# A change to a kernel

A Trainium2 kernel in raw Bass. Each change is traced through the code before it is run; then its result is given, and at the end why.

## The inputs

From the reference program:

~~~python
kernel_name = 'mk_macaron_d2_jaxref_r8_58c84e'
~~~

The reference program's inputs, by name, type and shape:

~~~text
L0_attn_x: float32 [32, 256, 128]
L0_attn_W_qkv: float32 [384, 128]
L0_attn_b_qkv: float32 [384]
L0_ffn_router_w: float32 [128, 8]
L0_ffn_w1: float32 [8, 128, 512]
L0_ffn_b1: float32 [8, 512]
L0_ffn_w2: float32 [8, 512, 128]
L0_ffn_b2: float32 [8, 128]
L0_ffn_gamma: float32 [8, 128]
L0_ffn_beta: float32 [8, 128]
L1_attn_w_q: float32 [128, 1024]
L1_attn_w_k: float32 [128, 1024]
L1_attn_w_v: float32 [128, 1024]
L1_attn_w_o: float32 [1024, 128]
L1_attn_rel_bias_table: float32 [32, 16]
L1_ffn_w_gate: float32 [352, 128]
L1_ffn_w_up: float32 [352, 128]
L1_ffn_w_down: float32 [128, 352]
~~~

## The kernel

This version passes the check below. Parts that the changes do not touch are left out, as marked.

~~~python
from contextlib import ExitStack
import numpy as np
import concourse.bass as bass
import concourse.mybir as mybir
F32 = mybir.dt.float32
F16 = mybir.dt.float16
I32 = mybir.dt.int32
U32 = mybir.dt.uint32
ALU = mybir.AluOpType
ACT = mybir.ActivationFunctionType
AX = mybir.AxisListType
P = 128
D = 128
SEQ = 256
BATCH = 32
TOKENS = BATCH * SEQ
TILES = TOKENS // P
GT = 4
GROUPS = TILES // GT
GN = GT * P
SEQ_TILES = SEQ // P
# ... lines 22 to 50 left out
        self.eng, self.sem, self.n = eng, sem, 0
# ... lines 52 to 54 left out
    def link(self, ins):
        self.n += 1
        ins.then_inc(self.sem, 1)
        self.eng.wait_ge(self.sem, self.n)
def rsqrt_guess(v, chain, y, var, t):
    chain.link(v.tensor_scalar(t.bitcast(I32), var.bitcast(I32), 1, None, ALU.logical_shift_right))
    chain.link(v.tensor_scalar(y.bitcast(I32), t.bitcast(I32), -1.0, RSQRT_MAGIC, ALU.mult, ALU.add))
def newton_step(v, chain, y, var, t):
    chain.link(v.scalar_tensor_tensor(t, y, 1.0, y, ALU.mult, ALU.mult))
    chain.link(v.scalar_tensor_tensor(t, t, -0.5, var, ALU.mult, ALU.mult))
    chain.link(v.scalar_tensor_tensor(y, t, 1.5, y, ALU.add, ALU.mult))
def rsqrt(v, chain, y, var, t):
    rsqrt_guess(v, chain, y, var, t)
    for _ in range(NEWTON_STEPS):
        newton_step(v, chain, y, var, t)
class LayerNorm:
    def __init__(self, mem, rows, eps):
        self.rows, self.eps = rows, eps
        self.stats = mem.sb("ln_stats", [P, rows, 6])
        self.mv = mem.sb("ln_mean_var", [P, rows, 2])
        self.var = mem.sb("ln_var", [P, rows])
        self.tmp = mem.sb("ln_tmp", [P, rows])
        self.rstd = mem.sb("ln_rstd", [P, rows])
    PARTS = 2 + NEWTON_STEPS
    def statistics(self, v, chain, x, first_part=0):
        for part in range(first_part, self.PARTS):
            self.statistics_part(v, chain, x, part)
    def statistics_part(self, v, chain, x, part):
        if part == 0:
            for r in range(self.rows):
                ins = v.bn_stats(self.stats[:, r, :], x(r))
            chain.link(ins)
        elif part == 1:
            for r in range(self.rows):
                ins = v.bn_aggr(self.mv[:, r, :], self.stats[:, r, :])
            chain.link(ins)
            chain.link(v.tensor_scalar(self.var[:], self.mv[:, :, 1], self.eps, None, ALU.add))
# ... lines 92 to 97 stand in the diff
            v.bn_stats(self.stats[:, t, :].rearrange("p t s -> p (t s)"), x_res[:, t, :].rearrange("p t d -> p (t d)"))
    def normalise(self, v, z, x):
        for r in range(self.rows):
            ins = v.tensor_scalar(z(r), x(r), self.mv[:, r, 0:1], self.rstd[:, r:r + 1], ALU.subtract, ALU.mult)
        return ins
def loop_groups(eng, first, last, body):
    if last > first:
        with eng.Fori(first, last) as i:
            body(i)
def there(i, n):
    return not isinstance(i, int) or 0 <= i + n < GROUPS
def loop_and_peel(eng, before, behind, body):
    for i in range(before):
        body(i)
    loop_groups(eng, before, GROUPS - behind, body)
    for i in range(GROUPS - behind, GROUPS):
        body(i)
def decay_attention(nc, name, x_res, ident, wqkv_dram, bqk_dram, bv_dram, decay_dram, combine):
    with ExitStack() as stack:
# ... lines 117 to 127 left out
        ln = LayerNorm(m, GT, 1e-5)
        shift = m.sb("shift", [P, GT])
        if combine:
            combine.allocate(m, GROUPS)
# ... lines 132 to 138 left out
        link = m.sem("link")
        stats_ready, z_ready = m.sem("stats_ready"), m.sem("z_ready")
# ... lines 141 to 157 left out
        def _(v):
            chain = Chain(v, link)
            def statistics(i):
                if combine:
                    combine.add(v, i)
                ln.statistics_part(v, chain, lambda r: x_res[:, i * GT + r, :], 0)
                if there(i, -1):
                    v.wait_ge(z_ready, i)
                ln.statistics(v, chain, None, first_part=1)
                v.scalar_tensor_tensor(shift[:], ln.mv[:, :, 0], -1.0, ln.rstd[:], ALU.mult, ALU.mult).then_inc(stats_ready, 1)
            def values(i):
                v.wait_ge(v_done, i + 1)
                v.tensor_tensor(val[:], v_ps[:], bv[:].unsqueeze(1).to_broadcast([P, GT, D]), ALU.add).then_inc(v_ready, 1)
            def body(i):
# ... lines 172 to 175 left out
                if there(i, 3):
                    statistics(i + 3)
                v.wait_ge(o_done, i + 1)
                xg = x_res[:, bass.ds(i * GT, GT), :]
                v.tensor_tensor(xg, o_ps[:], xg, ALU.add).then_inc(o_free, 1)
# ... lines 181 to 184 left out
            for i in range(3):
                statistics(i)
# ... lines 187 to 190 left out
        def _(act):
            def normalise(i):
                act.wait_ge(stats_ready, i + 1)
                if there(i, -1):
                    act.wait_ge(z_turned, i)
                for r in range(GT):
                    ins = act.activation(z[:, r:r + 1, :], x_res[:, bass.ds(i * GT + r, 1), :], ACT.Identity,
                                         bias=shift[:, r:r + 1], scale=ln.rstd[:, r:r + 1])
# ... lines 199 to 280 left out
EXPERTS = 8
# ... lines 282 to 287 left out
BLOCK_ROWS = BLOCK_TILES * P
REGION = TOKENS + BLOCK_ROWS
ROW = D + 1
STEP = 8
STEPS = TILES // STEP
SET = 2
SET_TILES = SET * BLOCK_TILES
# ... lines 295 to 322 left out
def route_tokens(nc, name, x_res, ident, a, w, dram_rows, scattered, stream):
    with ExitStack() as stack:
# ... lines 325 to 331 left out
        before = m.sb("before", [P, P], F16)
        ones = m.sb("ones", [P, P], F16)
        zeros = m.sb("zeros", [P, SPARE_TILES, ROW])
        slots_f32 = m.sb("slots_f32", [P, TILES * TOP_K + SPARE_TILES])
        slots = m.sb("slots", [P, TILES * TOP_K + SPARE_TILES], U32)
# ... lines 337 to 342 left out
        spread = m.sb("spread", [P, TILES])
        tanh = m.sb("tanh", [P, TILES])
        hot = m.sb("hot", [P, TILES, TOP_K, EXPERTS])
# ... lines 346 to 349 left out
        row = m.sb("row", [P, TILES, TOP_K])
        target = [m.sb(f"target{b}", [P, STEP, TOP_K], U32) for b in range(2)]
        tail = m.sb("tail", [1, EXPERTS], I32)
        ln = LayerNorm(m, STEP, 1e-5)
        shift = m.sb("shift", [P, STEP])
        count = m.sb("count", [P, EXPERTS])
        count_int = m.sb("count_int", [P, EXPERTS], I32)
        blocks = m.sb("blocks", [P, EXPERTS])
# ... lines 358 to 362 left out
        slot_of = slots[:, 0:TILES * TOP_K].rearrange("p (t k) -> p t k", k=TOP_K)
# ... lines 364 to 367 left out
        loaded, link = m.sem("loaded"), m.sem("link")
        stats_ready, z_ready, z_turned, zT_ready = m.sem("stats_ready"), m.sem("z_ready"), m.sem("z_turned"), m.sem("zT_ready")
# ... lines 370 to 377 left out
        def step_pairs(eng, pair, behind_first=None):
# ... lines 379 to 383 left out
        def behind(j, s, n):
            return not isinstance(j, int) or 0 <= 2 * j + s + n < STEPS
        @block.sync
        def _(sp):
# ... lines 388 to 406 left out
            for e in range(EXPERTS):
                at = sp.value_load(tail[0:1, e:e + 1], min_val=0, max_val=EXPERTS * REGION - BLOCK_ROWS)
                sp.dma_start(dram_rows[bass.ds(at, BLOCK_ROWS), :].rearrange("(t p) d -> p t d", p=P),
# ... lines 410 to 414 left out
        def _(v):
            chain = Chain(v, link)
            def statistics(i, first):
                if stream and isinstance(i, int) and i % 2 == 0 and i // 2 < STREAM_PARTS:
                    stream.wait_part(v, i // 2)
                ln.statistics_part(v, chain, lambda r: x_res[:, i * STEP + r, :], 0)
                if not first:
                    v.wait_ge(z_ready, i)
                ln.statistics(v, chain, None, first_part=1)
                v.scalar_tensor_tensor(shift[:], ln.mv[:, :, 0], -1.0, ln.rstd[:], ALU.mult, ALU.mult).then_inc(stats_ready, 1)
            def choose(j, s):
# ... lines 426 to 441 left out
                v.tensor_tensor(both[:], hot[:, tiles, 0, :], hot[:, tiles, 1, :], ALU.add).then_inc(both_ready, 1)
                v.wait_ge(counted, i + 1)
                chain.link(v.tensor_tensor(free[:], f_ps[:], taken[:].unsqueeze(1).to_broadcast([P, STEP, EXPERTS]), ALU.add))
                v.tensor_tensor(taken[:], taken[:], n_ps[:], ALU.add)
# ... lines 446 to 448 left out
                chain.link(v.tensor_reduce(row[:, tiles, :], picked[:], AX.X, ALU.add))
                if behind(j, s, -2):
                    v.wait_ge(scattered[s], j * SCATTERS)
                v.tensor_scalar(target[s][:], row[:, tiles, :], 0.0, None, ALU.add)
                v.tensor_copy(z[s][:, :, :, D:ROW].bitcast(U32), slot_of[:, tiles, :].unsqueeze(3)).then_inc(target_ready, 1)
            def pair(j):
                chain.restart()
                if stream and not isinstance(j, int):
                    for n in range(STREAM_PARTS):
                        stream.wait_part(v, n)
                for s in range(2):
                    if behind(j, s, 1):
                        statistics(j * 2 + s + 1, False)
# ... lines 462 to 467 left out
            def tables():
                chain.link(v.tensor_tensor(count[:], taken[:], region_start[:], ALU.subtract))
                chain.link(v.tensor_scalar(count_int[:], count[:], float(BLOCK_ROWS - 1), None, ALU.add))
                chain.link(v.tensor_scalar(count_int[:], count_int[:], BLOCK_ROWS.bit_length() - 1, None, ALU.logical_shift_right))
                chain.link(v.tensor_copy(blocks[:], count_int[:]))
                for e in range(EXPERTS):
                    chain.link(v.tensor_tensor(first_block[:, e + 1:e + 2], first_block[:, e:e + 1], blocks[:, e:e + 1], ALU.add))
                v.memset(offset[:, EXPERTS:EXPERTS + 1], float(EMPTY_START - (BLOCKS - EMPTY_BLOCKS) * BLOCK_ROWS))
                chain.link(v.scalar_tensor_tensor(offset[:, 0:EXPERTS], first_block[:, 0:EXPERTS], -float(BLOCK_ROWS), region_start[:],
                                                  ALU.mult, ALU.add))
# ... lines 478 to 481 left out
                chain.link(v.tensor_reduce(of_block[:, 0, :], reached[:], AX.X, ALU.add))
                chain.link(v.tensor_scalar(w["expert_of"][:, EXPERTS_AHEAD:], of_block[:, 0, :], -1.0, float(EXPERTS - 1), ALU.add, ALU.min))
                chain.link(v.tensor_tensor(reached[:], reached[:], rise[0:1, :].unsqueeze(1).to_broadcast([1, BLOCKS, EXPERTS + 1]),
                                           ALU.mult))
                chain.link(v.tensor_reduce(of_block[:, 1, :], reached[:], AX.X, ALU.add))
                chain.link(v.scalar_tensor_tensor(w["row_of"][:], block_ids[:], float(BLOCK_ROWS), of_block[:, 1, :], ALU.mult, ALU.add))
# ... lines 488 to 490 left out
            statistics(0, True)
# ... lines 492 to 494 left out
            v.tensor_copy(zeros[:, :, D:ROW].bitcast(U32), slots[:, TILES * TOP_K:TILES * TOP_K + SPARE_TILES].unsqueeze(2))
# ... lines 496 to 501 left out
            v.tensor_scalar(w["gate"][:, 0, :], tanh[:], -0.25, 0.25, ALU.mult, ALU.add)
            chain.link(v.tensor_scalar(w["gate"][:, 1, :], tanh[:], 0.25, 0.25, ALU.mult, ALU.add))
        @block.scalar
        def _(act):
            def normalise(j, s):
                i = j * 2 + s
                act.wait_ge(stats_ready, i + 1)
                if behind(j, s, -2):
                    act.wait_ge(scattered[s], j * SCATTERS)
                for r in range(STEP):
                    ins = act.activation(z[s][:, r:r + 1, 0, 0:D], x_res[:, bass.ds(i * STEP + r, 1), :], ACT.Identity,
                                         bias=shift[:, r:r + 1], scale=ln.rstd[:, r:r + 1])
# ... lines 514 to 526 left out
            def keep_high_w1():
                act.wait_ge(weights_loaded, 16 * 5)
                for e in range(EXPERTS):
                    if e > 0:
                        act.wait_ge(w1_ready, 2 * e)
                    act.activation(w["w1_high"][:, e, :, :], w1[:, e, :, :], ACT.Copy, scale=W1_SCALE).then_inc(w1_ready, 1)
            step_pairs(act, pair, keep_high_w1)
            act.wait_ge(spread_ready, STEPS)
            act.activation(tanh[:], spread[:], ACT.Tanh, scale=0.5).then_inc(tanh_ready, 1)
# ... lines 536 to 583 left out
def run_experts(nc, name, ident, w, dram_rows, dram_results, returned):
    with ExitStack() as stack:
# ... lines 586 to 597 left out
        ln = LayerNorm(m, 2 * SET_TILES, 1e-6)
# ... lines 599 to 601 left out
        link, z_turned, high_ready, low_ready = m.sem("link"), m.sem("z_turned"), m.sem("high_ready"), m.sem("low_ready")
# ... lines 603 to 613 left out
        def set_rings(eng, ring, unrolled=1):
# ... lines 615 to 618 left out
        def behind(j, q, n):
            return not isinstance(j, int) or 0 <= RING * j + q + n < SETS
        def early(n, first):
            return isinstance(n, int) and n < first
        def load_values(table, kind, highest):
            _, values = nc.values_load_multi_w_load_instructions(
                table, engines=[kind], min_val=0, max_val=highest,
                skip_runtime_bounds_check_because="counted up from zero in whole blocks and clamped where the table is made")
# ... lines 627 to 632 left out
        def tiles(b):
            return slice(b * BLOCK_TILES, (b + 1) * BLOCK_TILES)
        @block.sync
        def _(sp):
            def load_rows(n, q):
                starts = load_values(w["row_of"][0:1, bass.ds(n * SET, SET)], mybir.EngineType.SP,
                                     EMPTY_START + EMPTY_BLOCKS * BLOCK_ROWS - BLOCK_ROWS)
                for b, at in enumerate(starts):
                    sp.dma_start(z[q][:, tiles(b), :], dram_rows[bass.ds(at, BLOCK_ROWS), :].rearrange("(t p) d -> p t d", p=P))\
# ... lines 642 to 724 left out
        def _(act):
            def keep_high(n, b, s):
# ... lines 727 to 729 left out
                act.activation(zT_high[s][:, b, :], t_ps[b][:], ACT.Copy, scale=EXPERT_Z_SCALE).then_inc(high_ready, 1)
            def hidden(n, b, e):
                for half in range(HALVES):
                    act.wait_ge(h_done, (n * SET + b) * HALVES + (half + 1))
                    for c in range(half * 2, half * 2 + 2):
                        ins = act.activation(hT[:, b, c, :], h_ps[half][:, c % 2, :], ACT.Gelu, scale=1.0 / (EXPERT_Z_SCALE * W1_SCALE),
# ... lines 736 to 746 left out
            def there_is(j, n):
                return not isinstance(j, int) or 2 * j + n < SETS
# ... lines 749 to 759 left out
        def _(v):
# ... lines 761 to 765 left out
            def residual(n, q):
# ... lines 767 to 769 left out
                v.tensor_tensor(res[s][:], o_ps[s][:], z_b2[q][:], ALU.add).then_inc(o_free, 1)
                v.wait_ge(o_free, n + 1)
                for r in range(SET_TILES):
                    ins = v.bn_stats(ln.stats[:, s * SET_TILES + r, :], res[s][:, r, :])
                chain.link(ins)
                for r in range(SET_TILES):
                    ins = v.bn_aggr(ln.mv[:, s * SET_TILES + r, :], ln.stats[:, s * SET_TILES + r, :])
                chain.link(ins)
            def roots(first, last):
                at = slice(first * SET_TILES, last * SET_TILES)
                chain.link(v.tensor_scalar(ln.var[:, at], ln.mv[:, at, 1], ln.eps, None, ALU.add))
                rsqrt(v, chain, ln.rstd[:, at], ln.var[:, at], ln.tmp[:, at])
            def normalise(n, nth, q):
                s = q % 2
                v.wait_ge(affine_loaded[q], nth * SET_LOADS + SET_LOADS)
                for r in range(SET_TILES):
                    at = s * SET_TILES + r
                    ins = v.scalar_tensor_tensor(scaled[s][:, r, :], res[s][:, r, :], ln.mv[:, at, 0:1],
# ... lines 788 to 791 left out
                for r in range(SET_TILES):
                    at = s * SET_TILES + r
                    ins = v.scalar_tensor_tensor(result[s][:, r, :], scaled[s][:, r, :], ln.rstd[:, at:at + 1],
                                                 affine[q][:, r // BLOCK_TILES, BETA, :], ALU.mult, ALU.add)
                ins.then_inc(result_ready, 1)
            def ring(j):
                chain.restart()
                for q in range(RING):
# ... lines 800 to 804 left out
                    if behind(j, q, -2):
                        if q % 2 == 0:
                            roots(0, 2)
# ... lines 808 to 814 left out
            roots(0, 1)
            normalise(SETS - 2, SETS // RING - 1, RING - 2)
            residual(SETS - 1, RING - 1)
            roots(1, 2)
            normalise(SETS - 1, SETS // RING - 1, RING - 1)
        @block.gpsimd
        def _(pool):
            def add_b2(n, nth, q):
# ... lines 823 to 830 left out
                pool.tensor_tensor(z_b2[q][:].rearrange("p (b t) d -> p b t d", b=SET),
                                   z[q][:, :, 0:D].rearrange("p (b t) d -> p b t d", b=SET),
                                   b2[q][:].unsqueeze(2).to_broadcast(shape), ALU.add).then_inc(zb_ready, 1)
# ... lines 834 to 862 left out
class Combine:
# ... lines 864 to 874 left out
    def load(self, sp, i, first):
        for h in range(self.HALVES):
            if not (isinstance(i, int) and i == 0):
# ... lines 878 to 887 left out
    def load_all(self, sp):
        self.load(sp, 0, 0)
        loop_groups(sp, 1, self.groups, lambda i: self.load(sp, i, 0))
        loop_groups(sp, self.groups, GROUPS, lambda i: self.load(sp, i, self.groups))
    def weigh_second(self, act, i, first=0):
        for r in range(GT):
# ... lines 894 to 897 left out
            ins = act.activation(got, got, ACT.Copy, scale=self.gate[:, 1, t])
        ins.then_inc(self.weighted, 1)
    def add_first(self, v, i, first=0):
        for r in range(GT):
# ... lines 902 to 906 left out
            ins = v.scalar_tensor_tensor(x, got, self.gate[:, 0, t], x, ALU.mult, ALU.add)
        ins.then_inc(self.added_one, 1)
    def add_second(self, eng, i, first=0):
# ... lines 910 to 914 left out
        eng.tensor_tensor(xg, xg, second, ALU.add).then_inc(self.added, 1)
    def add(self, v, i, first=0):
# ... lines 917 to 921 left out
INNER = 352
INNER_CHUNKS = [(c, min(P, INNER - c)) for c in range(0, INNER, P)]
CHUNK_COUNT = len(INNER_CHUNKS)
PAD = CHUNK_COUNT * P - INNER
# ... lines 926 to 932 left out
class Fp4:
    def __init__(self, mem, name, width):
        self.width, self.blocks = width, width // FP4_BLOCK
        self.peak = mem.sb(name + "_peak", [P, self.blocks])
        self.scale = mem.sb(name + "_scale", [P, self.blocks])
        self.inverse = mem.sb(name + "_inverse", [P, self.blocks])
        self.ratio = mem.sb(name + "_ratio", [P, width])
        self.power = mem.sb(name + "_power", [P, width])
        self.steps = mem.sb(name + "_steps", [P, width])
    def blocked(self, ap):
        return ap.rearrange("p (n b) -> p n b", b=FP4_BLOCK)
    def per_block(self, ap):
        return ap.unsqueeze(2).to_broadcast([P, self.blocks, FP4_BLOCK])
    def peaks(self, v, src):
        return v.tensor_reduce(self.peak[:], self.blocked(src), AX.X, ALU.max, apply_absolute_value=True)
    def scales_of_peaks(self, v, chain):
        chain.link(v.tensor_scalar(self.scale[:], self.peak[:], 1.0 / FP4_MAX, 1e-12, ALU.mult, ALU.max))
        chain.link(v.reciprocal(self.inverse[:], self.scale[:]))
# ... lines 951 to 954 left out
    def divide(self, eng, src):
        return eng.tensor_tensor(self.blocked(self.ratio[:]), self.blocked(src), self.per_block(self.inverse[:]), ALU.mult)
# ... lines 957 to 959 left out
    def round_up(self, eng):
        return eng.tensor_tensor(self.steps[:], self.ratio[:], self.power[:], ALU.add)
    def round_back(self, eng):
        return eng.tensor_tensor(self.steps[:], self.steps[:], self.power[:], ALU.subtract)
# ... lines 964 to 967 left out
    def rescale(self, eng, out):
        return eng.tensor_tensor(self.blocked(out), self.blocked(self.steps[:]), self.per_block(self.scale[:]), ALU.mult)
class Fp4Stream:
    def __init__(self, mem, name, width, peak):
        self.width, self.blocks, self.peak = width, width // FP4_BLOCK, peak
        self.raised = mem.sb(name + "_raised", [P, self.blocks])
        self.scale = mem.sb(name + "_scale", [P, self.blocks])
        self.inverse = mem.sb(name + "_inverse", [P, self.blocks])
        self.ratio = mem.sb(name + "_ratio", [P, width])
        self.steps = mem.sb(name + "_steps", [P, width])
    def blocked(self, ap):
        return ap.rearrange("p (n b) -> p n b", b=FP4_BLOCK)
    def per_block(self, ap, blocks):
        return ap.unsqueeze(2).to_broadcast([P, blocks, FP4_BLOCK])
    def peaks(self, v, src):
        return v.tensor_reduce(self.peak, self.blocked(src), AX.X, ALU.max, apply_absolute_value=True)
    def raised_scales(self, v, floor):
        return v.scalar_tensor_tensor(self.raised[:], self.peak, 1.0 / FP4_MAX / JUST_UNDER_1,
                                      floor[:].to_broadcast([P, self.blocks]), ALU.mult, ALU.max)
    def scales(self, v, floor):
        return v.scalar_tensor_tensor(self.scale[:], self.peak, 1.0 / FP4_MAX, floor[:].to_broadcast([P, self.blocks]),
                                      ALU.mult, ALU.max)
    def invert(self, v):
        return v.reciprocal(self.inverse[:], self.raised[:])
    def divide(self, eng, src, part=0, parts=1):
        at, size, blocks = self.width // parts * part, self.width // parts, self.blocks // parts
        inverse = self.inverse[:, part * blocks:(part + 1) * blocks]
        return eng.tensor_tensor(self.blocked(self.ratio[:, at:at + size]), self.blocked(src[:, at:at + size]),
                                 self.per_block(inverse, blocks), ALU.mult)
    def size(self, act, sized, part=0, parts=1):
        at, size = self.width // parts * part, self.width // parts
        return act.activation(sized, self.ratio[:, at:at + size], ACT.Abs, scale=STEP_SCALE)
    def round_up(self, v, sized, part=0, parts=1):
        at, size = self.width // parts * part, self.width // parts
        return v.scalar_tensor_tensor(self.steps[:, at:at + size], sized, ROUND, self.ratio[:, at:at + size], ALU.max, ALU.add)
    def round_back(self, v, sized, part=0, parts=1):
# ... lines 1004 to 1011 stand in the diff
    def __init__(self, m, w_up_gate, w_down, ident, a):
        self.w_up_gate, self.w_down, self.ident, self.a = w_up_gate, w_down, ident, a
        self.rows = m.sb("rows", [P, self.HALVES + INNER])
        self.quant = Fp4(m, "w", self.HALVES + INNER)
        self.t_ps = [m.ps(f"w_ps{n}", [P, CHUNK_COUNT * P]) for n in range(3)]
        self.loaded, self.zeroed, self.quantised = m.sem("w_loaded"), m.sem("w_zeroed"), m.sem("w_quantised")
        self.turned, self.kept = m.sem("w_turned"), m.sem("w_kept")
    def load(self, sp):
        sp.wait_ge(self.zeroed, 1)
        for n, w in enumerate((self.a["w_gate"], self.a["w_up"])):
            for c, (at, rows_here) in enumerate(INNER_CHUNKS):
                col = (n * CHUNK_COUNT + c) * P
                sp.dma_start(self.rows[0:rows_here, col:col + P], w[at:at + rows_here, :]).then_inc(self.loaded, 16)
        sp.dma_start(self.rows[:, self.HALVES:self.HALVES + INNER], self.a["w_down"]).then_inc(self.loaded, 16)
    def zero(self, v):
        v.memset(self.rows[:], 0.0).then_inc(self.zeroed, 1)
    def quantise(self, v, chain):
# ... lines 1029 to 1032 left out
        self.quant.rescale(v, self.rows[:]).then_inc(self.quantised, 1)
    def turn(self, pe):
        pe.wait_ge(self.quantised, 1)
        for n in range(2):
            for c in range(CHUNK_COUNT):
                col = (n * CHUNK_COUNT + c) * P
                ins = pe.transpose(self.t_ps[n][:, c * P:(c + 1) * P], self.rows[:, col:col + P], self.ident[:])
            ins.then_inc(self.turned, 1)
        for c, (at, size) in enumerate(INNER_CHUNKS):
            ins = pe.transpose(self.t_ps[2][0:size, c * P:(c + 1) * P], self.rows[:, self.HALVES + at:self.HALVES + at + size],
                               self.ident[:])
        ins.then_inc(self.turned, 1)
    def keep(self, act):
        act.wait_ge(self.turned, 3)
        for n in range(2):
            act.activation(self.w_up_gate[:, n * INNER:(n + 1) * INNER], self.t_ps[n][:, 0:INNER], ACT.Copy).then_inc(self.kept, 1)
# ... lines 1049 to 1055 stand in the diff
        z = m.sb("z", [P, GT * D])
        zq = m.sb("zq", [P, GT * D])
        zqT = m.sb("zqT", [P, GN])
        z_sizes = m.sb("z_sizes", [P, GT * D])
        silu = m.sb("silu", [P, PAIR, INNER])
        h = m.sb("h", [P, GT * INNER])
        hq = m.sb("hq", [P, GT * INNER + PAD])
        hqT = [m.sb(f"hqT{b}", [P, CHUNK_COUNT, P]) for b in range(2)]
        shift = m.sb("shift", [P, TILES])
        floor = m.sb("floor", [P, 1])
        gate_ps = m.ps("gate_ps", [P, PAIR, 512])
        up_ps = m.ps("up_ps", [P, PAIR, 512])
        t_ps = m.ps("t_ps", [P, GN])
        o_ps = m.ps("o_ps", [P, GT, D])
        size_ps = m.ps("size_ps", [P, PAIR, 512])
        HALVES = GT // PAIR
        HALF_W = PAIR * INNER
        h_sizes = [size_ps[:, r % PAIR, 0:INNER] for r in range(GT)]
        quant_h = Fp4Stream(m, "h", GT * INNER, size_ps[:, 0, INNER:INNER + GT * INNER // FP4_BLOCK])
        quant_z = Fp4Stream(m, "z", GT * D, size_ps[:, 1, INNER:INNER + GT * D // FP4_BLOCK])
        link, pad_ready, stats_ready = m.sem("link"), m.sem("pad_ready"), m.sem("stats_ready")
# ... lines 1077 to 1080 left out
        h_rounded, hq_ready = m.sem("h_rounded"), m.sem("hq_ready")
        h_turned, hqT_ready, o_done, o_free = m.sem("h_turned"), m.sem("hqT_ready"), m.sem("o_done"), m.sem("o_free")
# ... lines 1083 to 1087 left out
        def _(sp):
# ... lines 1089 to 1094 left out
            if out_dram is not None:
                loop_groups(sp, 0, GROUPS, store)
                sp.wait_ge(stored, 16 * GROUPS)
        @block.vector
        def _(v):
# ... lines 1100 to 1112 left out
            def hidden(i, half):
# ... lines 1114 to 1117 left out
                at = half * HALF_W
                v.tensor_tensor(h[:, at:at + HALF_W].rearrange("p (r n) -> p r n", n=INNER), silu[:],
                                up_ps[:, :, 0:INNER], ALU.mult).then_inc(h_ready, 1)
            def h_scales(i):
                v.wait_ge(h_ready, (i + 1) * HALVES)
                chain.link(quant_h.peaks(v, h[:]))
                chain.link(quant_h.raised_scales(v, floor))
                quant_h.invert(v).then_inc(h_inverted, 1)
            def h_round(i, half):
                if half == 0:
                    v.wait_ge(h_sized, i * GT + 1)
                    if there(i, -1):
                        v.wait_ge(hq_ready, i)
                    quant_h.scales(v, floor)
                for r in range(half * PAIR, half * PAIR + PAIR):
                    if r > 0:
                        v.wait_ge(h_sized, i * GT + (r + 1))
                    chain.link(quant_h.round_up(v, h_sizes[r], r, GT))
                    quant_h.round_back(v, h_sizes[r], r, GT).then_inc(h_rounded, 1)
            def add_output(i):
                v.wait_ge(o_done, i + 1)
                xg = x_res[:, bass.ds(i * GT, GT), :]
                v.scalar_tensor_tensor(xg, o_ps[:], 0.5, xg, ALU.mult, ALU.add).then_inc(o_free, 1)
            def body(i):
                chain.restart()
                hidden(i, 0)
                if there(i, -1):
                    h_round(i - 1, 0)
                if there(i, 1):
                    z_round(i + 1)
                if there(i, -1):
                    h_round(i - 1, 1)
                hidden(i, 1)
                h_scales(i)
                if there(i, -2):
                    add_output(i - 2)
                if there(i, 2):
                    z_scales(i + 2)
            v.sem_inc(o_free, 1)
            chain.restart()
# ... lines 1158 to 1169 stand in the diff
            groups_in_order(v, body)
            chain.restart()
            raw_for_attention(0)
            for half in range(HALVES):
                h_round(GROUPS - 1, half)
            raw_for_attention(1)
            add_output(GROUPS - 2)
            raw_for_attention(2)
            add_output(GROUPS - 1)
        @block.gpsimd
        def _(pool):
            def z_divide(i):
                pool.wait_ge(z_inverted, i + 1)
                if there(i, -1):
                    pool.wait_ge(z_rounded, i)
                quant_z.divide(pool, z[:]).then_inc(z_divided, 1)
            def z_rescale(i):
# ... lines 1187 to 1189 left out
                quant_z.rescale(pool, zq[:]).then_inc(zq_ready, 1)
            def h_divide(i):
                pool.wait_ge(h_inverted, i + 1)
                for half in range(HALVES):
                    quant_h.divide(pool, h[:], half, HALVES).then_inc(h_divided, 1)
            def h_rescale(i):
                pool.wait_ge(h_rounded, (i + 1) * GT)
                if there(i, -1):
                    pool.wait_ge(h_turned, i * GT)
                quant_h.rescale(pool, hq[:, 0:GT * INNER]).then_inc(hq_ready, 1)
            def body(i):
                if there(i, 1):
                    z_rescale(i + 1)
                if there(i, -1):
                    h_rescale(i - 1)
                h_divide(i)
                if there(i, 2):
                    z_divide(i + 2)
            pool.memset(hq[:, GT * INNER:GT * INNER + PAD], 0.0).then_inc(pad_ready, 1)
# ... lines 1209 to 1221 stand in the diff
                                         bias=shift[:, t], scale=ln.rstd[:, t])
                ins.then_inc(z_ready, 1)
            def z_size(i):
                act.wait_ge(z_divided, i + 1)
                if there(i, -1):
                    act.wait_ge(z_rounded, i)
                quant_z.size(act, z_sizes[:]).then_inc(z_sized, 1)
            def h_size(i, r):
                if r % PAIR == 0:
                    act.wait_ge(h_divided, i * HALVES + (r // PAIR + 1))
                if r == 1 and there(i, 2):
                    act.wait_ge(z_inverted, i + 3)
                if r >= PAIR:
                    act.wait_ge(h_rounded, i * GT + (r - PAIR + 1))
                quant_h.size(act, h_sizes[r], r, GT).then_inc(h_sized, 1)
# ... lines 1237 to 1241 left out
            def gates(i, half):
# ... lines 1243 to 1245 left out
                act.activation(silu[:], gate_ps[:, :, 0:INNER], ACT.Silu).then_inc(silu_ready, 1)
            def h_turn(i, r):
                act.wait_ge(h_turned, i * GT + (r + 1))
                act.activation(hqT[r % 2][:], t_ps[:, 0:CHUNK_COUNT * P].rearrange("p (c t) -> p c t", t=P),
                               ACT.Copy).then_inc(hqT_ready, 1)
            def finish(i):
                if not isinstance(i, int) or i >= 2:
# ... lines 1253 to 1277 left out
            act.wait_ge(stats_ready, 1)
# ... lines 1279 to 1284 left out
            last = GROUPS - 1
            finish(GROUPS)
# ... lines 1287 to 1294 left out
        def _(pe):
# ... lines 1296 to 1302 left out
                    ins = pe.transpose(t_ps[:, r * P:(r + 1) * P], zq[:, r * D:(r + 1) * D], ident[:])
                ins.then_inc(z_turned, 1)
            def project(ps, done, half, n):
                for q in range(PAIR):
                    r = half * PAIR + q
                    ins = pe.matmul(ps[:, q, 0:INNER], zqT[:, r * P:(r + 1) * P], w_up_gate[:, n * INNER:(n + 1) * INNER],
                                    start=True, stop=True)
                ins.then_inc(done, 1)
            def project_gate(i, half):
                pe.wait_ge(zqT_ready, i + 1)
                if there(i, -1) or half > 0:
                    pe.wait_ge(silu_ready, i * HALVES + half)
                project(gate_ps, gate_done, half, 0)
            def project_up(i, half):
                if there(i, -1) or half > 0:
# ... lines 1318 to 1325 stand in the diff
                        pe.wait_ge(zqT_ready, GROUPS)
                if there(i, -1) or r > 0:
                    pe.wait_ge(hqT_ready, i * GT + r)
                for c, (at, _) in enumerate(INNER_CHUNKS):
                    ins = pe.transpose(t_ps[:, c * P:(c + 1) * P], hq[:, r * INNER + at:r * INNER + at + P], ident[:])
                ins.then_inc(h_turned, 1)
            def down(i, r):
                pe.wait_ge(hqT_ready, i * GT + (r + 1))
                if r == 0:
                    pe.wait_ge(o_free, i + 1)
                for c, (_, size) in enumerate(INNER_CHUNKS):
                    ins = pe.matmul(o_ps[:, r, :], hqT[r % 2][0:size, c, :], w_down[0:size, c, :],
                                    start=(c == 0), stop=(c == CHUNK_COUNT - 1))
                if r == GT - 1:
# ... lines 1340 to 1367 left out
            last = GROUPS - 1
# ... lines 1369 to 1380 left out
PROBS = 8
# ... lines 1382 to 1394 left out
FIRST_BANK = ((Q, 0), (Q, 1), (V, 0), (V, 2))
SECOND_BANK = ((K, 0), (K, 1), (V, 1), (V, 3))
# ... lines 1397 to 1399 left out
class PositionBias:
# ... lines 1401 to 1427 left out
    def turn_round(self, act):
        act.wait_ge(self.skewed, 16 * SEQ_TILES)
        for t in range(SEQ_TILES):
            act.activation(self.bias[:, t, :, :], self.reversed[:, t, :, ::-1], ACT.Copy, scale=SCORE_SCALE).then_inc(self.bias_ready, 1)
# ... lines 1432 to 1435 left out
def combine_and_prepare(nc, name, x_res, ident, bias, w_up_gate, w_down, norms, combine, a):
    with ExitStack() as stack:
# ... lines 1438 to 1440 left out
        link = m.sem("link")
        if combine:
            combine.allocate(m, GROUPS)
# ... lines 1444 to 1453 left out
        def _(act):
# ... lines 1455 to 1468 left out
            if combine:
                weigh_groups(C1_TURN_AT, GROUPS)
        @block.gpsimd
        def _(pool):
            if combine:
                combine.add_second(pool, 0)
                loop_groups(pool, 1, GROUPS, lambda i: combine.add_second(pool, i))
        @block.vector
        def _(v):
            chain = Chain(v, link)
            def statistics(i):
                v.wait_ge(combine.added, i + 1)
                norms.raw(v, i * GT, GT, x_res)
            def complete(i):
                combine.add_first(v, i)
                statistics(i - C1_STATS_LAG)
# ... lines 1485 to 1491 left out
            if combine:
                loop_groups(v, C1_QUANTISE_AT, GROUPS, complete)
                for i in range(GROUPS - C1_STATS_LAG, GROUPS):
                    statistics(i)
# ... lines 1496 to 1510 left out
def bias_attention(nc, name, x_res, ident, bias, norms, weights, raw_done):
    with ExitStack() as stack:
# ... lines 1513 to 1519 left out
        shift = m.sb("shift", [P, TILES])
# ... lines 1521 to 1529 left out
        parts = [m.sb(f"parts{b}", [P, 2, SEQ_TILES, SEQ], F16) for b in range(PROBS)]
# ... lines 1531 to 1537 left out
        link = m.sem("link")
        stats_ready, z_ready, act_done, act_taken = m.sem("stats_ready"), m.sem("z_ready"), m.sem("act_done"), m.sem("act_taken")
# ... lines 1540 to 1556 left out
        HIGH, LOW = range(2)
        def kept(g, part, use):
            of, n = use
            return (val[g % 2][:, part, n, :], VALUE_SCALE / (Z_SCALE * B_SCALE)) if of == V else \
                (qkT[g % 2][:, part, of, n, :], QK_SCALE / (Z_SCALE * A_SCALE))
        def last_group(i):
            return isinstance(i, int) and i == GROUPS - 1
# ... lines 1564 to 1569 left out
        def first_group(i):
            return isinstance(i, int) and i == 0
# ... lines 1572 to 1587 left out
        def a_heads(n):
            first = n // 2 * 2 * QUAD + n % 2
            return slice(first, n // 2 * 2 * QUAD + 2 * QUAD, 2)
# ... lines 1591 to 1607 left out
        def early(i, k, n):
            return isinstance(i, int) and i * GROUP_UNITS + k < n
# ... lines 1610 to 1618 left out
        def _(sp):
# ... lines 1620 to 1626 left out
            def turn_parts(i, k):
# ... lines 1628 to 1632 left out
                sp.dma_start_transpose(probT[k % TURNS][:].rearrange("p a t c q -> p (a t c) q"),
                                       parts[k % PROBS][:].rearrange("p a t n -> p (a t n)")).then_inc(turned[k % TURNS], 16)
# ... lines 1635 to 1639 left out
            loop_groups(sp, 1, GROUPS, group)
        @block.vector
        def _(v):
# ... lines 1643 to 1647 left out
            def biased_max(i, k):
# ... lines 1649 to 1653 left out
                for t in range(SEQ_TILES):
                    ins = v.tensor_tensor_reduce(neg[k % NEGS][:, t, :], s_ps[k % SCORES][:, t, :], bias[:, t, h, :], -1.0 / SCORE_SCALE, HUGE,
                                                 ALU.add, ALU.min, neg_max[k % NEGS][:, t:t + 1])
# ... lines 1657 to 1660 left out
            def low_part(i, k):
                v.wait_ge(part_high[0], pair_use(i, k))
                for t in range(SEQ_TILES):
                    ins = v.scalar_tensor_tensor(parts[k % PROBS][:, LOW, t, :], prob[k % PROBS][:, t, :],
                                                 scaled_inverse[k % PROBS][:, t:t + 1], parts[k % PROBS][:, HIGH, t, :], ALU.mult, ALU.subtract)
                ins.then_inc(part_low[0], 1)
            def keep_low_second(i, g, n):
                v.wait_ge(v_high, second_number(i, g, n))
                (high, scale), (low, _) = (kept(g, part, SECOND_BANK[n]) for part in (HIGH, LOW))
                v.scalar_tensor_tensor(low, v_ps[:], scale, high, ALU.mult, ALU.subtract).then_inc(v_taken, 1)
# ... lines 1671 to 1674 left out
            def keep_low_first(i, g, n):
                v.wait_ge(high_ready, first_number(i, g, n))
                (high, scale), (low, _) = (kept(g, part, FIRST_BANK[n]) for part in (HIGH, LOW))
                v.scalar_tensor_tensor(low, act_ps[:], scale, high, ALU.mult, ALU.subtract).then_inc(act_taken, 1)
            def add_output(i, b):
                v.wait_ge(o_turned[b], i + 1)
                xs = x_res[:, bass.ds(i * GT + b * SEQ_TILES, SEQ_TILES), :]
                v.tensor_tensor(xs, o_ps[b][:, 1, :].rearrange("p (t d) -> p t d", d=D), xs, ALU.add).then_inc(o_added[b], 1)
# ... lines 1683 to 1706 left out
            norms.raw(v, raw_done, TILES - raw_done, x_res)
            chain.link(v.memset(norms.tmp[:], 0.0))
            norms.statistics(v, chain, None, first_part=1)
            v.scalar_tensor_tensor(shift[:], norms.mv[:, :, 0], -1.0, norms.rstd[:], ALU.mult, ALU.mult).then_inc(stats_ready, 1)
# ... lines 1711 to 1725 left out
            loop_groups(v, 1, GROUPS - 1, lambda i: body(i, False, True))
            body(GROUPS - 1, False, False)
            last = GROUPS - 1
# ... lines 1729 to 1732 left out
        def _(act):
            def normalise(i):
                for r in range(GT):
                    t = bass.ds(i * GT + r, 1)
                    ins = act.activation(z[:, r:r + 1, :], x_res[:, t, :], ACT.Identity, bias=shift[:, t], scale=norms.rstd[:, t])
                ins.then_inc(z_ready, 1)
            def high_part(i, k):
# ... lines 1740 to 1742 left out
                act.activation(parts[k % PROBS][:, HIGH, :, :], prob[k % PROBS][:], ACT.Copy).then_inc(part_high[1], 1)
            def exponent(i, k):
# ... lines 1745 to 1747 left out
                for t in range(SEQ_TILES):
                    ins = act.activation(prob[k % PROBS][:, t, :], neg[k % NEGS][:, t, :], ACT.Exp, bias=neg_max[k % NEGS][:, t:t + 1],
                                         scale=-1.0, accum_out=total[k % PROBS][:, t:t + 1])
                ins.then_inc(exp_ready, 1)
            def take_high_z(number):
                act.wait_ge(act_done, number + 1)
                act.activation(zT[:, 0, :], act_ps[:], ACT.Copy, scale=Z_SCALE).then_inc(high_ready, 1)
            def take_high_first(i, g, n):
                act.wait_ge(act_done, first_number(i, g, n))
                high, scale = kept(g, HIGH, FIRST_BANK[n])
                act.activation(high, act_ps[:], ACT.Copy, scale=scale).then_inc(high_ready, 1)
            def take_high_second(i, g, n):
                act.wait_ge(v_done, second_number(i, g, n))
                high, scale = kept(g, HIGH, SECOND_BANK[n])
                act.activation(high, v_ps[:], ACT.Copy, scale=scale).then_inc(v_high, 1)
            def keep_output(i, b):
# ... lines 1764 to 1766 left out
                act.activation(outT[b][:], o_ps[b][:, 0, :], ACT.Copy, scale=OUT_SCALE).then_inc(o_kept[b], 1)
# ... lines 1768 to 1787 left out
            for of in (Q, K):
                act.activation(wqk_high[:, of], wqk[:, of], ACT.Copy, scale=A_SCALE).then_inc(qk_high, 1)
            for m_done, n in enumerate(FOLD_ORDER):
                act.wait_ge(b_done, m_done + 1)
                act.activation(b_high[:, a_heads(n), :], a_bank(n), ACT.Copy, scale=B_SCALE).then_inc(b_high_kept, 1)
            act.wait_ge(stats_ready, 1)
# ... lines 1794 to 1801 left out
            loop_groups(act, 1, GROUPS - 1, lambda i: body(i, False, True))
            body(GROUPS - 1, False, False)
            last = GROUPS - 1
# ... lines 1805 to 1808 left out
        def _(pool):
            def high_part(i, k):
# ... lines 1811 to 1815 left out
                for t in range(SEQ_TILES):
                    ins = pool.tensor_scalar(parts[k % PROBS][:, HIGH, t, :], prob[k % PROBS][:, t, :], inverse[k % PROBS][:, t:t + 1],
# ... lines 1818 to 1826 left out
            def low_part(i, k):
                pool.wait_ge(part_high[1], pair_use(i, k))
                pool.tensor_tensor(parts[k % PROBS][:, LOW, :, :], prob[k % PROBS][:], parts[k % PROBS][:, HIGH, :, :], ALU.subtract)\
# ... lines 1830 to 1840 left out
            loop_groups(pool, 1, GROUPS - 1, lambda i: body(i, True))
            body(GROUPS - 1, False)
            low_part(GROUPS - 1, GROUP_UNITS - 1)
        @block.tensor
        def _(pe):
            def turn_z(i, number):
                pe.wait_ge(z_ready, i + 1)
                if not (isinstance(i, int) and i == 0):
# ... lines 1849 to 1856 left out
            def project(out, g, use):
                src = zT if g <= 1 else keyT
                of, n = use
                if of == V:
                    toks, heads = slice(n * P, (n + 1) * P), slice(g * QUAD, (g + 1) * QUAD)
# ... lines 1862 to 1870 left out
            def project_second(i, g, n):
                number = second_number(i, g, n)
                if not (isinstance(number, int) and number == 1):
# ... lines 1874 to 1879 left out
            def scores(i, k):
# ... lines 1881 to 1886 left out
                toks = slice(b * SEQ, (b + 1) * SEQ)
                passes = ((HIGH, HIGH), (HIGH, LOW), (LOW, HIGH))
                for t in range(SEQ_TILES):
                    rows = slice(b * SEQ + t * P, b * SEQ + (t + 1) * P)
                    for n, (q_part, k_part) in enumerate(passes):
                        for h in range(2):
                            half = slice(h * D_HEAD, (h + 1) * D_HEAD)
# ... lines 1894 to 1897 left out
            def outputs(i, k):
# ... lines 1899 to 1906 left out
                cols = slice(hd * D, (hd + 1) * D)
# ... lines 1908 to 1936 left out
            for n in FOLD_ORDER:
                for j, h in enumerate(range(HEADS)[a_heads(n)]):
                    rows = slice(h % 2 * D_HEAD, h % 2 * D_HEAD + D_HEAD)
# ... lines 1940 to 1952 left out
            loop_groups(pe, 1, GROUPS - 1, lambda i: body(i, False, True))
            body(GROUPS - 1, False, False)
            last = GROUPS - 1
# ... lines 1956 to 1961 left out
class Stream:
# ... lines 1963 to 1966 left out
    def load_part(self, eng, n):
        per = TILES // STREAM_PARTS
# ... lines 1969 to 1975 left out
def build(nc, a, out):
    x_dram = a["x"].rearrange("(t p) d -> p t d", p=P)
    out_dram = out.rearrange("(t p) d -> p t d", p=P)
    with ExitStack() as stack:
        m = Memory(nc, stack, "top_", clears=False)
        x_res = m.sb("x_res", [P, TILES, D])
        ident = m.sb("ident", [P, P])
        stream = Stream(m, x_res, ident, x_dram, a["ident"])
        w_up_gate = m.sb("w_up_gate", [P, 2 * INNER])
        w_down = m.sb("w_down", [P, CHUNK_COUNT, P])
        bias = m.sb("bias", [P, SEQ_TILES, HEADS, SEQ])
        norms = LayerNorm(m, TILES, 1e-5)
        dram_rows, dram_results = sparse_buffers(nc)
        routes = {"gate": m.sb("gate", [P, TOP_K, TILES])}
# ... lines 1990 to 2063 left out
~~~

## The check

Each version is built for the chip and then run in the instruction-level simulator with its race detector on. The run must end, and the outputs must be finite and agree with the reference within bounds. A version can fail by a data race, a semaphore race, a deadlock, NaN or inf, wrong values, a read of memory that it has not written, or a refusal by the build. The simulator fills memory that was never written with NaN and refuses most reads of bytes that still belong to an earlier tile.

## Change 1, to the kernel above

~~~diff
--- before.py
+++ after.py
@@ -92,6 +92,14 @@
             rsqrt_guess(v, chain, self.rstd[:], self.var[:], self.tmp[:])
         else:
             newton_step(v, chain, self.rstd[:], self.var[:], self.tmp[:])
+    def aggregate(self, v, first, count):
+        for r in range(first, first + count):
+            ins = v.bn_aggr(self.mv[:, r, :], self.stats[:, r, :])
+        return ins
+    def roots(self, v, chain, first, count):
+        span = slice(first, first + count)
+        chain.link(v.tensor_scalar(self.var[:, span], self.mv[:, span, 1], self.eps, None, ALU.add))
+        rsqrt(v, chain, self.rstd[:, span], self.var[:, span], self.tmp[:, span])
     def raw(self, v, first, count, x_res):
         for r in range(count):
             t = bass.ds(first + r, 1)
@@ -1004,8 +1012,10 @@
         at, size = self.width // parts * part, self.width // parts
         steps = self.steps[:, at:at + size]
         return v.scalar_tensor_tensor(steps, sized, ROUND, steps, ALU.max, ALU.subtract, reverse1=True)
-    def rescale(self, eng, out):
-        return eng.tensor_tensor(self.blocked(out), self.blocked(self.steps[:]), self.per_block(self.scale[:], self.blocks), ALU.mult)
+    def rescale(self, eng, out, part=0, parts=1):
+        at, size, blocks = self.width // parts * part, self.width // parts, self.blocks // parts
+        scale = self.scale[:, part * blocks:(part + 1) * blocks]
+        return eng.tensor_tensor(self.blocked(out[:, at:at + size]), self.blocked(self.steps[:, at:at + size]), self.per_block(scale, blocks), ALU.mult)
 class Fp4Weights:
     HALVES = 2 * CHUNK_COUNT * P
     LOADS = 16 * (2 * CHUNK_COUNT + 1)
@@ -1049,7 +1059,8 @@
         for c, (_, size) in enumerate(INNER_CHUNKS):
             act.activation(self.w_down[0:size, c, :], self.t_ps[2][0:size, c * P:(c + 1) * P], ACT.Copy).then_inc(self.kept, 1)
         act.wait_ge(self.kept, 2 + CHUNK_COUNT)
-RAW_BESIDE_END = (8, 12, 28)
+RAW_BESIDE_END = (8, 12, 18)
+FIRST_TILES, TILES_BESIDE_SCALES = 2 * GT, 24
 def fp4_ffn(nc, name, x_res, ident, w_up_gate, w_down, ln, raw_there, out_dram, attention):
     with ExitStack() as stack:
         m = Memory(nc, stack, name)
@@ -1158,12 +1169,21 @@
             chain.link(v.memset(floor[:], FP4_FLOOR))
             if not raw_there:
                 ln.raw(v, 0, TILES, x_res)
+            def shifts(first, count):
+                span = slice(first, first + count)
+                v.scalar_tensor_tensor(shift[:, span], ln.mv[:, span, 0], -1.0, ln.rstd[:, span], ALU.mult, ALU.mult).then_inc(stats_ready, 1)
             chain.link(v.memset(ln.tmp[:], 0.0))
-            ln.statistics(v, chain, None, first_part=1)
-            v.scalar_tensor_tensor(shift[:], ln.mv[:, :, 0], -1.0, ln.rstd[:], ALU.mult, ALU.mult).then_inc(stats_ready, 1)
+            chain.link(ln.aggregate(v, 0, FIRST_TILES))
+            ln.roots(v, chain, 0, FIRST_TILES)
+            shifts(0, FIRST_TILES)
+            ln.aggregate(v, FIRST_TILES, TILES_BESIDE_SCALES)
             z_scales(0)
+            rest = FIRST_TILES + TILES_BESIDE_SCALES
+            chain.link(ln.aggregate(v, rest, TILES - rest))
             z_round(0)
             z_scales(1)
+            ln.roots(v, chain, FIRST_TILES, TILES - FIRST_TILES)
+            shifts(FIRST_TILES, TILES - FIRST_TILES)
             def raw_for_attention(n):
                 if attention:
                     ln.raw(v, sum(RAW_BESIDE_END[:n]), RAW_BESIDE_END[n], x_res)
@@ -1209,13 +1229,20 @@
             z_divide(0)
             z_rescale(0)
             z_divide(1)
+            def h_rescale_by_tile(i):
+                for r in range(GT):
+                    pool.wait_ge(h_rounded, i * GT + (r + 1))
+                    pool.wait_ge(h_turned, (i - 1) * GT + (r + 1))
+                    quant_h.rescale(pool, hq[:, 0:GT * INNER], r, GT).then_inc(hq_ready, 1)
             groups_in_order(pool, body)
-            h_rescale(GROUPS - 1)
+            h_rescale_by_tile(GROUPS - 1)
         @block.scalar
         def _(act):
             def normalise(i):
                 if there(i, -1):
                     act.wait_ge(z_divided, i)
+                if isinstance(i, int) and i * GT == FIRST_TILES:
+                    act.wait_ge(stats_ready, 2)
                 for r in range(GT):
                     t = bass.ds(i * GT + r, 1)
                     ins = act.activation(z[:, r * D:(r + 1) * D], x_res[:, t, :].rearrange("p t d -> p (t d)"), ACT.Identity,
@@ -1318,8 +1345,9 @@
                     pe.wait_ge(h_ready, i * HALVES + half)
                 project(up_ps, up_done, half, 1)
             def h_turn(i, r):
+                if r == 0 or not there(i, 1):
+                    pe.wait_ge(hq_ready, i + (r + 1 if not there(i, 1) else 1))
                 if r == 0:
-                    pe.wait_ge(hq_ready, i + 1)
                     if there(i, 2):
                         pe.wait_ge(zqT_ready, i + 3)
                     else:
~~~

### Trace

1. The hunks in order.
 - `LayerNorm` gains `aggregate` and `roots`, touching `mv`, `stats`, `var`, `rstd` and `tmp` by span.
 - `Fp4Stream.rescale` gains `part, parts` and slices `out`, `steps` and `scale`.
 - `RAW_BESIDE_END` goes from (8, 12, 28) to (8, 12, 18). `FIRST_TILES` = 8 and `TILES_BESIDE_SCALES` = 24 are new.
 - The Vector prologue splits the statistics: tiles 0-7, then 8-31, then 32-63. `stats_ready` gets two increments.
 - Pool: the last group is rescaled by tile, with four increments of `hq_ready`.
 - Scalar: `normalise` waits `stats_ready` 2 at group 2.
 - Tensor: `h_turn` waits `hq_ready` before every tile of the last group.

2. Sizes: TILES = 8192/128 = 64, GT = 4, GROUPS = 16. INNER = 352, so `INNER_CHUNKS` = (0,128), (128,128), (256,96), and PAD = 32. `hq` has 4*352 + 32 = 1440 columns.

3. Are the aggregates complete? 8 + 24 + 32 = 64, so every tile of `mv` is written. The 24 in the middle carry no increment. `chain.link(ln.aggregate(v, rest, TILES - rest))` waits on a later instruction of the same Vector queue, which the Trainium skill's PSUM page describes as strict FIFO. `roots(8, 56)` reads `mv[:, 8:64, 1]` only after that link. The `stats` bytes come from `ln.raw` or the earlier stage, and `chain.link(v.memset(ln.tmp[:], 0.0))` comes behind the local writes. Closed.

4. `roots` links the `var` write, then `rsqrt` links the guess and each Newton step on the same span. The form with sliced APs is legal, as `run_experts` slices `ln.rstd[:, at]` in the same call. `shifts(0, 8)` reads linked `rstd[:, 0:8]` and increments `stats_ready` to 1. `shifts(8, 56)` brings it to 2.

5. Does the second `roots` collide with Scalar reads? Scalar in groups 0 and 1 reads `shift[:, t]` and `ln.rstd[:, t]` for t = 0..7. Vector writes columns 8..63. The bytes are disjoint. Group 2 reads t = 8, behind `if isinstance(i, int) and i * GT == FIRST_TILES`, wait 2. That needs group 2 to be called with an integer. The calls of `normalise` are left out; groups later than 2 follow it in the Scalar queue. The printed lines show no fault.

6. Could wait 2 deadlock? Before its second increment Vector runs `z_scales(0)`, `z_round(0)`, `z_scales(1)`. These belong to groups 0 and 1, which need only `stats_ready` 1. `normalise(2)` needs `z_divided` 2, and that comes from `z_inverted` 2, produced by `z_scales(1)` ahead of the roots. No cycle is visible.

7. `RAW_BESIDE_END` sums to 38. `raw_for_attention(2)` covers tiles 20..37, all with outputs added long before. `bias_attention` completes `TILES - raw_done`. Where `raw_done` is formed is left out, so nothing is claimed there.

8. `rescale` with parts: at = 352*r, size 352, and the scale slice is a quarter of the blocks. `divide` already slices by part in the same manner. The defaults give the whole width for `quant_z`. `Fp4Weights` uses `Fp4.rescale`, which is unchanged. Pool operands remain in SBUF, so the rule that GpSimd cannot touch PSUM is kept.

9. Counts of `hq_ready`: groups 0..14 give 15, and group 15 gives 16, 17, 18, 19. In `h_turn(15, r)`, `there(15, 1)` is false, so the wait is 15 + r + 1 = 16..19. A middle group, i = 7, r = 0, waits 8. Vector's `h_round(15, 0)` waits 15, which is met by the rescale of group 14, so `scale` is free. The counts agree and each wait can be met.

10. Inputs of the per-tile rescale: tile r waits `h_rounded` 60 + r + 1, raised by `round_back` of tile r. `quant_h.scales` stands earlier in the Vector queue. Vector then writes `steps` for tile r+1, disjoint from Pool's read of tile r. Closed.

11. Overwriting group 14 in `hq`: Pool tile r waits `h_turned` 14*4 + r + 1, i.e. 57..60. Transposes of group 14 that touch tile r's columns are those of tile r and possibly of tile r-1. Both have finished at that count. Closed for the old contents.

12. Which columns does the transpose of one tile read in group 15? The line is `pe.transpose(t_ps[:, c * P:(c + 1) * P], hq[:, r * INNER + at:r * INNER + at + P], ident[:])`. It takes P = 128 columns even for the chunk of size 96. For r = 0, c = 2 it reads hq columns 256..383. Tile 0 ends at 351, so columns 352..383 belong to tile 1. For r = 1 it reads up to 735, and tile 2 starts at 704. For r = 2 it reads up to 1087, and tile 3 starts at 1056. For r = 3 it reads up to 1439, whose last 32 are the pad.

13. Does anything order Pool's write of tile 1 with that read? PE's `h_turn(15, 0)` needs `hq_ready` 16, meaning only tile 0 is written. Pool's tile 1 writes columns 352..703 after `h_rounded` 62 and `h_turned` 58. The value 58 is reached by group 14; the transpose of (15, 0) would give 61. `h_rounded` 62 comes from Vector after `h_sized` 62, and the printed `h_size` waits for tile 1 name no `h_turned`. So Pool does not wait for PE's read, and PE does not wait for Pool's write. The same pair occurs for r = 1 and r = 2.

14. Was this ordered earlier? With one whole rescale and a single `hq_ready` increment, all four tiles stood before any transpose of the group. The new tile-wise release removes exactly that order.

15. Do the values suffer? Columns 352..383 land in output partitions 96..127 of chunk 2, and `down` reads `hqT[r % 2][0:size, c, :]` with size 96. The stray values are finite and dropped, since the region holds group 14's or group 15's data. The output would be right, but the overlap of bytes between a Pool write and a PE read is unordered.

16. Weighing: the prologue split, the counts and the slices close as far as the printed lines go. The unordered pair in `hq` columns 352..383, 704..735 and 1056..1087 exists on every schedule, and the detector looks at accesses, not at use of the result. No deadlock or earlier failure was found. The forecast is a data race on `hq` between `h_rescale_by_tile` and `h_turn` of the last group.

Verdict before the run: it fails with a data race (chance of passing: 6 in 100).

### Result

The version failed with a data race.

~~~text
RaceCondition: Single-core race (core 0)
READ(p4_hq) without proper synchronization with prior op WRITE(p4_hq) which is Pool instruction #793, but this READ is only synchronized with Pool instructions through #792.
Prior Instruction I-21774 :  PL TensorTensor wait:S[p4_h_turned]>=58 out=[dt.float32@p4_hq_set+352:[[1440, 128], [1, 352]]] in=[dt.float32@p4_h_steps_set+352:[[1408, 128], [1, 352]], dt.float32@p4_h_scale_set+22:[[88, 128], [1, 22], [0, 16]]] op=AluOpType.mult  update:S[p4_hq_ready]++1
Current Instruction I-22414 :  PE Matmult out=[dt.float32@p4_t_ps_set+256:[[512, 128], [1, 128]]] in=[dt.float32@top_ident_set:[[128, 128], [1, 128]], dt.float32@p4_hq_set+256:[[1440, 128], [1, 128]]] start_tensor_calc=True stop_tensor_calc=True is_transpose=True tile_size=(128, 128) tile_position=(0, 0)  update:S[p4_h_turned]++1
~~~

## Trying a fix

Steps 12 to 14 found this fault. The message's write is Pool #793, r = 1 at `hq` column 352, waiting `h_turned` 58; its read is PE's r = 0, c = 2 transpose at column 256. `hq_ready` 16 covers only #792. PE must also wait for the next tile's rescale.

~~~diff
--- before.py
+++ after.py
@@ -1347,5 +1347,5 @@
             def h_turn(i, r):
                 if r == 0 or not there(i, 1):
-                    pe.wait_ge(hq_ready, i + (r + 1 if not there(i, 1) else 1))
+                    pe.wait_ge(hq_ready, i + (min(r + 2, GT) if not there(i, 1) else 1))
                 if r == 0:
                     if there(i, 2):
~~~

The last group now waits for `hq_ready` 17, 18, 19, 19, so each 128-column read follows both tiles that it touches. Pool raises 19 at most, and its four writes need only `h_turned` 57 to 60, all from group 14, so no cycle with PE arises. The old whole rescale needed `h_rounded` 64 before any transpose, so the left-out Scalar order likely permits this. A fault hidden in the split statistics, such as a non-integer `normalise(2)`, is the main remaining risk. Chance of passing: 88 in 100.

The patched version passed the check.

The run confirms that the wait cures the fault in the simulator; the patched version was not run on a chip. It gives up overlapping a tile's transposes with the next rescale. Chunks 0 and 1 wait too, though only chunk 2 crosses. The wait for the next tile could instead stand just before chunk 2. "need only `h_turned`" omits `h_rounded` 61 to 64. The Scalar order was a guess, marked likely.

## Why change 1 failed

The message gives the rule: a read must be synchronised with the prior write of its bytes. Before the change, one rescale wrote all four tiles ahead of its single increment, which protected the same wide read.

A chip would likely return the right output (not run). The Trainium skill's TensorE page gives `out = in.T @ identity`, so the stray columns reach only partitions that `down` leaves out.

The trace in hindsight. The forecast was right, and steps 12 and 13 decided it. Step 7 leaves `raw_done` open, and step 5 leaves open how group 2 of `normalise` is called. Since the patched version changes only the PE wait and passes, the simulator raised no fault from either place. Step 15's harmless output is an inference from the code that no run here isolates.

To carry over. When one whole-buffer write is split into tiles with one increment each, compare the full width each reader takes, padding included, with the tile its wait covers. A fixed 128-column read of a 96-column chunk that runs into the next tile must be ordered with that tile's write too, for example by a wait for that tile's increment or by that tile's write waiting for the read, unless the read is cut to its own columns.
